# A change to a kernel

A Trainium2 kernel in raw Bass. Each change is traced through the code before it is run; then its result is given, and at the end why.

## The inputs

From the reference program:

~~~python
kernel_name = 'mk_seq_postln_d1_jaxref_r8_f4a712'
_drawn_inputs = setup_inputs
def setup_inputs(seed: int=0):
    np.random.seed(seed)
    _w = jnp.asarray
    def _L0_attn_setup():
        import jax, jax.numpy as jnp
        import numpy as np
        B, T, DM = (2, 256, 128)
        DH = 128
        NH = DM // DH
        ROTARY_BASE = 10000.0
        def fractional_rope(x, base):
            dh = x.shape[-1]
            rot, skip = jnp.split(x, 2, axis=-1)
            width = rot.shape[-1]
            half = width // 2
            t = rot.shape[-2]
            positions = jnp.arange(t)[:, None]
            dims = jnp.arange(half)
            ang_freqs = jnp.power(base, -dims / half)[None, :]
            radians = positions * ang_freqs
            cos = jnp.cos(radians).astype(x.dtype)
            sin = jnp.sin(radians).astype(x.dtype)
            even, odd = jnp.split(rot, 2, axis=-1)
            r_even = even * cos - odd * sin
            r_odd = even * sin + odd * cos
            return jnp.concatenate([r_even, r_odd, skip], axis=-1)
        key = jax.random.key(seed)
        ks = jax.random.split(key, 5)
        scale = (1.0 / DM) ** 0.5
        x = jax.random.normal(ks[0], (B, T, DM), dtype=jnp.float32)
        wq = jax.random.normal(ks[1], (NH, DM, DH), dtype=jnp.float32) * scale
        wk = jax.random.normal(ks[2], (NH, DM, DH), dtype=jnp.float32) * scale
        wv = jax.random.normal(ks[3], (NH, DM, DH), dtype=jnp.float32) * scale
        wo = jax.random.normal(ks[4], (NH * DH, DM), dtype=jnp.float32) * (1.0 / (NH * DH)) ** 0.5
        return {'x': x, 'wq': wq, 'wk': wk, 'wv': wv, 'wo': wo}
    _L0_attn_in = _L0_attn_setup()
    def _L0_ffn_setup():
        import jax, jax.numpy as jnp
        import numpy as np
        def _binarize(w):
            alpha = jax.lax.stop_gradient(jnp.mean(jnp.abs(w), axis=1, keepdims=True))
            bw = alpha * jnp.sign(w)
            return w + jax.lax.stop_gradient(bw - w)
        key = jax.random.key(seed)
        k1, k2, k3, k4, k5 = jax.random.split(key, 5)
        D, H = (128, 512)
        x = jax.random.normal(k1, (64, 196, D), dtype=jnp.float32)
        w1 = jax.random.normal(k2, (H, D), dtype=jnp.float32) * 0.02
        b1 = jax.random.normal(k3, (H,), dtype=jnp.float32) * 0.02
        w2 = jax.random.normal(k4, (D, H), dtype=jnp.float32) * 0.02
        b2 = jax.random.normal(k5, (D,), dtype=jnp.float32) * 0.02
        return {'x': x, 'w1': w1, 'b1': b1, 'w2': w2, 'b2': b2}
    _L0_ffn_in = _L0_ffn_setup()
    _d = {'L0_attn_x': _L0_attn_in['x'], 'L0_attn_wq': _L0_attn_in['wq'], 'L0_attn_wk': _L0_attn_in['wk'], 'L0_attn_wv': _L0_attn_in['wv'], 'L0_attn_wo': _L0_attn_in['wo'], 'L0_ffn_w1': _L0_ffn_in['w1'], 'L0_ffn_b1': _L0_ffn_in['b1'], 'L0_ffn_w2': _L0_ffn_in['w2'], 'L0_ffn_b2': _L0_ffn_in['b2']}
    _x0 = _d['L0_attn_x']
    _d['L0_attn_x'] = jax.random.normal(jax.random.fold_in(jax.random.key(seed), 1), (8, 1024, 128), dtype=_x0.dtype)
    del _x0
    return _d
def setup_inputs(seed=0):
    import zlib
    import numpy as np
    out = dict(_drawn_inputs(seed))
    spreads = {}
    factors = {'L0_attn_wq': 6.157, 'L0_attn_wk': 6.087, 'L0_ffn_b1': 8.0, 'L0_ffn_b2': 2.786}
    for name, (base, spread) in spreads.items():
        noise = np.random.default_rng([zlib.crc32(name.encode()), seed]).standard_normal(out[name].shape)
        drawn = base * np.exp(spread * noise) if base else spread * noise
        out[name] = jnp.asarray(drawn.astype(out[name].dtype))
    for name, factor in factors.items():
        out[name] = (out[name] * factor).astype(out[name].dtype)
    return out
~~~

## The kernel

This version passes the check below. Parts that the changes do not touch are left out, as marked.

~~~python
import numpy as np
import concourse.bass as bass
from concourse import mybir
from contextlib import ExitStack
F32 = mybir.dt.float32
F32R = mybir.dt.float32r
BF16 = mybir.dt.bfloat16
ALU = mybir.AluOpType
ACT = mybir.ActivationFunctionType
AX = mybir.AxisListType
LN_EPS = 1e-5
MASKED = -1e30
def attention_ffn_kernel(nc, x, wq, wk, wv, wo, w1, b1, w2, b2, cos_t, sin_t, out):
    B, T, D = x.shape
    H = w1.shape[0]
    P = 128
    NT = T // P
    NF = H // P
    BANK = 512
    TG = BANK // P
    NG = NT // TG
    ROT = D // 2
    BLK = 32
    NB = P // BLK
    QK = 2 * D
    GROUPS = (range(0, 4), range(4, NT))
    SPOT = {r: (g, rows[-1] - r) for g, rows in enumerate(GROUPS) for r in rows}
    SQUARES = [TG * rows[-1] + 1 for rows in GROUPS]
    GROUP_IN = 16 * NB * NB
    LN_STEPS = 8
    LN2_STEPS = 9
    LAST = B - 1
    LATE = GROUPS[1]
    SHARED = (LAST - 2, LAST - 1)
    BY_PE = {rc: n + 1 for n, rc in enumerate((r, c) for c in (0, LAST) for r in LATE)}
    ctx = ExitStack()
    with ctx:
        def sb(name, shape, dt=F32):
            return ctx.enter_context(nc.sbuf_tensor(name, shape, dt))
        def sem(name):
            return ctx.enter_context(nc.semaphore(name))
        ident = sb("ident", [P, P])
# ... lines 43 to 45 left out
        sin_sb = sb("sin_sb", [P, NT, ROT])
# ... lines 47 to 57 left out
        xT = sb("xT", [P, T])
        xT_hi = sb("xT_hi", [P, T], F32R)
        xT_lo = sb("xT_lo", [P, T], F32R)
# ... lines 61 to 65 left out
        xa = [sb(f"xa{i}", [P, NT, D]) for i in range(2)]
# ... lines 67 to 93 left out
        pairs = [ctx.enter_context(nc.psum_tensor(f"pair{i}", [P, 2 * BANK], F32)) for i in range(3)]
        banks = [ctx.enter_context(nc.psum_tensor(f"bank{i}", [P, BANK], F32)) for i in range(2)]
        pair_of, bank_of = {}, {}
        s_wvo_in, s_wq_in, s_wk_in, s_table_in, s_ffn_in = (
            sem(n) for n in ("s_wvo_in", "s_wq_in", "s_wk_in", "s_table_in", "s_ffn_in"))
        s_bias_in = sem("s_bias_in")
        s_xq_in = sem("s_xq_in")
        s_x0_in = [sem(f"s_x0_in{h}") for h in range(NG)]
        s_xa_in, s_stored = ([sem(f"{n}{i}") for i in range(2)] for n in ("s_xa_in", "s_stored"))
# ... lines 103 to 107 left out
        def sems(name, n):
            return [sem(f"{name}{i}") for i in range(n)]
        s_qk, s_qkT, s_score, s_px, s_attn = (
            sems("s_qk", NG), sems("s_qkT", 4), sems("s_score", NT), sems("s_px", NT), sems("s_attn", NG))
        s_x1T, s_up, s_down, s_yTok = sems("s_x1T", NG), sems("s_up", NF), sems("s_down", NG), sems("s_yTok", NG)
        s_xT_hi, s_tok, s_qkT_hi, s_exp, s_pxT = (
            sems("s_xT_hi", NG), sems("s_tok", NG), sems("s_qkT_hi", 4), sems("s_exp", NT), sems("s_pxT", NG))
        s_x1T_hi, s_gelu, s_hid_hi, s_yT = sems("s_x1T_hi", NG), sems("s_gelu", NF), sems("s_hid_hi", NF), sems("s_yT", NG)
        s_xT, s_rot_mul, s_qkT_lo, s_max, s_turned = (
            sems("s_xT", NG), sems("s_rot_mul", NG), sems("s_qkT_lo", 4), sems("s_max", NT), sems("s_turned", NT))
        s_rinv, s_res1, s_stat1, s_x1, s_x1T_lo = (
            sems("s_rinv", NG), sems("s_res1", NT), sems("s_stat1", NG), sems("s_x1", NG), sems("s_x1T_lo", NG))
# ... lines 120 to 124 left out
        s_xT_lo, s_rot_add, s_hid_lo, s_ln1, s_ln2 = (
            sems("s_xT_lo", NG), sems("s_rot_add", NG), sems("s_hid_lo", NF), sems("s_ln1", NG), sem("s_ln2"))
        def half(h):
            return slice(h * BANK, (h + 1) * BANK)
        def tiles(h):
            return range(TG * h, TG * (h + 1))
        def by_squares(r, c):
            return sum((r, i) not in BY_PE for i in range(c + 1))
        def carried(g, c):
            return (16 * NB if g == 0 else GROUP_IN) * by_squares(GROUPS[g][-1], c)
        def squares(r, first, last):
            return slice(SPOT[r][1] + TG * first, SPOT[r][1] + TG * last + 1, TG)
        def columns(r):
            first = BANK - (r + 1) * P // 2 if r == TG else 0
            return first, first + (r + 1) * P
        def live(c):
            return 0 <= c < B
        def tokens_of(c):
            return x[c].rearrange("(n p) d -> p n d", p=P)
        low_dram = nc.dram_tensor("low_squares", (P, NB, SQUARES[0], BLK), F32, kind="Internal").ap()
        block = ctx.enter_context(nc.Block())
        @block.sync
        def _(sp):
            def stripe(c, n):
                return (xq[n * BLK:(n + 1) * BLK, :].rearrange("j (m i) -> j m i", i=BLK),
                        x[c].rearrange("(m j) d -> j m d", j=BLK)[:, :, n * BLK:(n + 1) * BLK])
            sp.dma_start(xa[0][:, 0:TG, :], tokens_of(0)[:, 0:TG, :]).then_inc(s_x0_in[0], 16)
            sp.dma_start(w_raw[:, D:2 * D], wk[0]).then_inc(s_wk_in, 16)
            for n in range(NB):
                sp.dma_start(*stripe(1, n)).then_inc(s_xq_in, 16)
            sp.dma_start(wv_sb, wv[0]).then_inc(s_wvo_in, 16)
            sp.dma_start(wo_sb, wo).then_inc(s_wvo_in, 16)
            sp.dma_start(w1_sb, w1.rearrange("(p f) d -> p f d", f=NF)).then_inc(s_ffn_in, 16)
            sp.dma_start(w2_sb, w2).then_inc(s_ffn_in, 16)
            sp.dma_start(b1_sb[:, :], b1.rearrange("(p f) -> p f", f=NF)).then_inc(s_bias_in, 16)
            sp.dma_start(b2_sb[:, :], b2.rearrange("(p a) -> p a", a=1)).then_inc(s_bias_in, 16)
            def stripes(c):
                for h in range(NG):
                    sp.wait_ge(s_xT[h], c)
                for n in range(NB):
                    sp.dma_start(*stripe(c, n)).then_inc(s_xq_in, 16)
            def tokens(c):
                if c > 1:
                    sp.wait_ge(s_res1[NT - 1], c - 1)
                sp.dma_start(xa[c % 2][:, :, :], tokens_of(c)).then_inc(s_xa_in[c % 2], 16)
            def carry(g, c):
                if by_squares(GROUPS[g][-1], c) == 1:
                    sp.wait_ge(s_const, 5 + 4)
                sp.wait_ge(s_turned[GROUPS[g][-1]], by_squares(GROUPS[g][-1], c))
                if c > 0:
                    sp.wait_ge(s_px[GROUPS[g][-1]], c)
                for n in range(NB):
                    for k in range(NB):
                        sp.dma_start(probT[g][k * BLK:(k + 1) * BLK, n, :, :],
                                     turned[g][n * BLK:(n + 1) * BLK, k, :, :]).then_inc(s_probT_in[g], 16)
            def low_out(c):
                if c == 0:
                    sp.wait_ge(s_const, 5 + 4)
                else:
                    sp.wait_ge(s_probT_in[0], carried(0, c - 1))
                sp.wait_ge(s_turned[GROUPS[0][-1]], c + 1)
                sp.dma_start(low_dram, turned[0][:, :, :, :]).then_inc(s_low_out, 16)
            def low_in(c):
                sp.wait_ge(s_low_out, 16 * (c + 1))
                if c > 0:
                    sp.wait_ge(s_px[GROUPS[0][-1]], c)
                blocks = low_dram.rearrange("(n j) k m i -> k j n (m i)", j=BLK)
                for k in range(NB):
                    sp.dma_start(probT[0][k * BLK:(k + 1) * BLK, :, :, :].rearrange("j n m i -> j n (m i)"), blocks[k]
                                 ).then_inc(s_probT_in[0], 16)
            def store(c):
                sp.wait_ge(s_y, c + 1)
                if c in SHARED:
                    sp.wait_ge(s_y_pool, 1 + SHARED.index(c))
                sp.dma_start(out[c].rearrange("(n p) d -> p n d", p=P), res2[c % 2][:, :, :]).then_inc(s_stored[c % 2], 16)
            def store_half(h, c):
                sp.wait_ge(s_y_act, h + 1)
                sp.wait_ge(s_y_dve, h + 1)
                ts = slice(TG * h, TG * (h + 1))
                sp.dma_start(out[c].rearrange("(n p) d -> p n d", p=P)[:, ts, :], res2[c % 2][:, ts, :]
                             ).then_inc(s_stored[c % 2], 16)
            stripes(2)
            low_out(0)
            low_in(0)
            stripes(3)
            tokens(1)
            stripes(B - 4)
            low_out(1)
            low_in(1)
            carry(1, 1)
            tokens(2)
            stripes(B - 3)
            low_out(2)
            low_in(2)
            carry(1, 2)
            stripes(B - 2)
            tokens(3)
            low_out(3)
            low_in(3)
# ... lines 224 to 252 left out
        def _(pool):
            pool.memset(ident[:, :], 0.0).then_inc(s_const, 1)
            pool.wait_ge(s_const, 1)
            pool.affine_select(out=ident[:, :], in_=ident[:, :], compare_op=ALU.not_equal, fill=1.0,
# ... lines 257 to 267 left out
                def after(n):
                    pool.wait_ge(done, before + n)
# ... lines 270 to 277 left out
                pool.tensor_scalar(part, m2, 1.0 / D, LN_EPS, ALU.mult, ALU.add).then_inc(done, 1)
                after(4)
                pool.tensor_tensor(square, semi, semi, ALU.mult).then_inc(done, 1)
                after(6)
                pool.tensor_tensor(part, part, square, ALU.add).then_inc(done, 1)
                after(7)
                pool.tensor_tensor(rstd, part, minus_half[:, ts], ALU.pow).then_inc(done, 1)
            def xT_low(h, c):
                pool.wait_ge(s_xT_hi[h], c + 1)
                if c > 0:
                    pool.wait_ge(s_qk[h], c)
                pool.tensor_tensor(xT_lo[:, half(h)], xT[:, half(h)], xT_hi[:, half(h)].bitcast(F32),
                                   ALU.subtract).then_inc(s_xT_lo[h], 1)
            def rotation_sum(h, c):
                pool.wait_ge(s_rot_mul[h], c + 1)
                if c > 0:
                    pool.wait_ge(s_qkT[2 * h + 1], c)
                four = tok[:, TG * h:TG * (h + 1), :].rearrange("p n (j d) -> p n j d", d=D)
                pool.tensor_tensor(four[:, :, :, 0:ROT], rot_cos[:, h, :, :, :], rot_sin[:, h, :, :, :],
                                   ALU.add).then_inc(s_rot_add[h], 1)
            def first_factors(h, c):
                pool.wait_ge(s_stat1[h], c + 1)
                norm_factors(stat1, ln1, slice(TG * h, TG * (h + 1)), s_ln1[h], LN_STEPS * c, 1.0)
            def second_factors(c):
                pool.wait_ge(s_stat2[0], c + 1)
                pool.wait_ge(s_stat2[1], c + 1)
                if c > 0:
                    pool.wait_ge(s_y, c)
                norm_factors(stat2, ln2, slice(0, NT), s_ln2, LN2_STEPS * c, -1.0)
                pool.wait_ge(s_ln2, LN2_STEPS * c + LN_STEPS)
                pool.tensor_tensor(ln2[:, 6, :], ln2[:, 2, :], ln2[:, 7, :], ALU.mult).then_inc(s_ln2, 1)
            def first_rstd(h, c):
                ts = slice(TG * h, TG * (h + 1))
                pool.wait_ge(s_ln1[h], LN_STEPS * c + 3)
                pool.tensor_tensor(ln1[:, 7, ts], ln1[:, 5, ts], minus_half[:, ts], ALU.pow).then_inc(s_ln1[h], 1)
            def second_rstd(h, c):
                ts = slice(TG * h, TG * (h + 1))
                pool.wait_ge(s_ln2_end[h], 3)
                pool.tensor_tensor(ln2[:, 7, ts], ln2[:, 5, ts], minus_half[:, ts], ALU.pow).then_inc(s_ln2_end[h], 1)
                pool.wait_ge(s_ln2_end[h], 4)
                pool.tensor_tensor(ln2[:, 6, ts], ln2[:, 4, ts], ln2[:, 7, ts], ALU.mult).then_inc(s_ln2_end[h], 1)
            def second_norm(t, c):
                if t == TG:
                    pool.wait_ge(s_ln2, LN2_STEPS * (c + 1))
                ins = pool.tensor_scalar(res2[c % 2][:, t, :], res2[c % 2][:, t, :], ln2[:, 7, t:t + 1], ln2[:, 6, t:t + 1],
                                         ALU.mult, ALU.add)
                if t == NT - 1:
                    ins.then_inc(s_y_pool, 1)
            def hidden_low(j, c):
                pool.wait_ge(s_hid_hi[j], c + 1)
                if c > 0:
                    pool.wait_ge(s_down[NG - 1], c)
                pool.tensor_tensor(hid_lo[:, j, :], hid[:, j, :], hid_hi[:, j, :].bitcast(F32),
                                   ALU.subtract).then_inc(s_hid_lo[j], 1)
            xT_low(0, 1)
            xT_low(1, 1)
            rotation_sum(0, 1)
            rotation_sum(1, 1)
            xT_low(0, 2)
            xT_low(1, 2)
            rotation_sum(0, 2)
            xT_low(0, 3)
            xT_low(1, 3)
            first_factors(0, 0)
            rotation_sum(1, 2)
# ... lines 343 to 421 left out
        def _(pe):
            def keep_warm(n):
                for _ in range(n):
                    pe.matmul(pairs[2][:, 0:BANK], warm[:, 0:P], warm[:, :], start=True, stop=True)
            pe.wait_ge(s_warm, 1)
            keep_warm(8)
            pe.wait_ge(s_const, 2)
            def wait_freed(task, i, c):
                if task == "score":
                    pe.wait_ge(s_exp[i], c + 1)
                if task == "x0T":
                    pe.wait_ge(s_xT_lo[i], 1)
                if task == "wvo":
                    pe.wait_ge(s_prep, 2)
                if task == "qk":
                    pe.wait_ge(s_tok[i], c + 1)
                if task == "up":
                    pe.wait_ge(s_gelu[i], c + 1)
                if task == "up_half":
                    h, q = divmod(i, 2)
                    for j in (2 * q, 2 * q + 1):
                        pe.wait_ge(s_hid_lo[j], c + 1 + h)
                if task == "rowT":
                    pe.wait_ge(s_rowT_act, BY_PE[i, c])
                    pe.wait_ge(s_rowT_dve, BY_PE[i, c])
                if task == "px":
                    pe.wait_ge(s_pxT[i], c + 1)
                if task == "attn":
                    pe.wait_ge(s_res1[TG * i + TG - 1], c + 1)
                if task == "down":
                    pe.wait_ge(s_yT[i], c + 1)
# ... lines 453 to 458 left out
                if task == "yTok":
                    pe.wait_ge(s_res2[i], c + 1)
            def next_pair(*task):
                pair_of[task] = pairs[len(pair_of) % len(pairs)]
                if len(pair_of) > len(pairs):
                    wait_freed(*list(pair_of)[-1 - len(pairs)])
                return pair_of[task]
            def next_bank(*task):
                bank_of[task] = banks[len(bank_of) % len(banks)]
                if len(bank_of) > len(banks):
                    wait_freed(*list(bank_of)[-1 - len(banks)])
                return bank_of[task]
            def turn_x0(h):
                pe.wait_ge(s_x0_in[h], 16)
                dst = next_bank("x0T", h, 0)
                for t in range(TG):
                    ins = pe.transpose(dst[:, t * P:(t + 1) * P], xa[0][:, TG * h + t, :], ident[:, :])
                ins.then_inc(s_xT[h], 1)
            def setup_turn_wv():
                pe.wait_ge(s_wvo_in, 32)
                pe.transpose(next_bank("wvo", 0, 0)[:, 0:P], wv_sb, ident[:, :]).then_inc(s_prep_pe, 1)
            def setup_wvo():
                pe.wait_ge(s_prep, 1)
                pe.matmul(bank_of["wvo", 0, 0][:, P:P + D], wvT, wo_sb, start=True, stop=True).then_inc(s_prep_pe, 1)
            def fill(n):
                if len(pair_of) >= len(pairs):
                    wait_freed(*list(pair_of)[-len(pairs)])
                for _ in range(n):
                    pe.matmul(pairs[len(pair_of) % len(pairs)][:, 0:BANK], warm[:, 0:P], warm[:, :], start=True, stop=True)
            def setup_turn_sgn1():
                pe.wait_ge(s_signs, 1)
                dst = next_bank("sgn", 0, 0)
                for f in range(NF):
                    ins = pe.transpose(dst[:, f * P:(f + 1) * P], sgn1[:, f, :], ident[:, :])
                ins.then_inc(s_signs_pe, 1)
            def setup_turn_sgn2():
                pe.wait_ge(s_signs, 2)
                dst = next_bank("sgn", 1, 0)
                blocks = sgn2.rearrange("d (p f) -> d f p", f=NF)
                for f in range(NF):
                    ins = pe.transpose(dst[:, f * P:(f + 1) * P], blocks[:, f, :], ident[:, :])
                ins.then_inc(s_signs_pe, 1)
            def scores(r, c):
                for n in (0, 1) if r < TG else (2, 3):
                    pe.wait_ge(s_qkT_lo[n], c + 1)
                dst = next_pair("score", r, c)
                me = slice(r * P, (r + 1) * P)
                parts = [(qkT_hi, qkT_hi), (qkT_hi, qkT_lo), (qkT_lo, qkT_hi)]
                first, last = columns(r)
                for lo, hi in ((first, min(last, BANK)), (BANK, last)):
                    if lo >= hi:
                        continue
                    for n, (qp, kp) in enumerate(parts):
                        ins = pe.matmul(dst[:, lo:hi], qp[:, 0, me], kp[:, 1, lo - first:hi - first],
                                        start=n == 0, stop=n == 2)
                ins.then_inc(s_score[r], 1)
            def weigh_group(g, first, last, c):
                rows = GROUPS[g]
                if first == 0:
# ... lines 518 to 520 left out
                    elif g == 0:
                        pe.wait_ge(s_xa_in[c % 2], 16 * ((c + 1) // 2))
                    pe.wait_ge(s_probT_in[g], carried(g, c))
                    next_bank("px", g, c)
# ... lines 525 to 542 left out
            def project_out(h, c):
                if c == 0 and h == 0:
                    pe.wait_ge(s_prep, 2)
                pe.wait_ge(s_pxT[h], c + 1)
                dst = next_bank("attn", h, c)
                for t in range(TG):
                    ins = pe.matmul(dst[:, t * D:(t + 1) * D], pxT[:, TG * (h + 1) - 1 - t, :], wvo[:, :], start=True, stop=True)
                ins.then_inc(s_attn[h], 1)
            def turn_x1(h, c):
                pe.wait_ge(s_x1[h], c + 1)
                dst = next_bank("x1T", h, c)
                for t in range(TG):
                    ins = pe.transpose(dst[:, t * P:(t + 1) * P], x1[c % 2][:, TG * h + t, :], ident[:, :])
                ins.then_inc(s_x1T[h], 1)
            def up(j, c):
# ... lines 558 to 566 left out
                ins.then_inc(s_up[j], 1)
            def project(h, c):
                pe.wait_ge(s_xT_lo[h], c + 1)
                if c == 0 and h == 0:
                    pe.wait_ge(s_wqk, 2)
                dst = next_pair("qk", h, c)
                for n in range(TG):
                    me = slice((TG * h + n) * P, (TG * h + n + 1) * P)
                    cols = slice(n * QK, (n + 1) * QK)
                    pe.matmul(dst[:, cols], xT_hi[:, me], w_hi[:, :], start=True, stop=False)
                    pe.matmul(dst[:, cols], xT_hi[:, me], w_lo[:, :], start=False, stop=False)
                    ins = pe.matmul(dst[:, cols], xT_lo[:, me], w_hi[:, :], start=False, stop=True)
                ins.then_inc(s_qk[h], 1)
            def turn_qk(n, c):
                pe.wait_ge(s_rot_add[n // 2], c + 1)
                pe.wait_ge(s_tok[n // 2], c + 1)
                dst = next_bank("qkT", n, c)
                for t in range(TG):
                    ins = pe.transpose(dst[:, t * P:(t + 1) * P],
                                       tok[:, TG * (n // 2) + t, (n % 2) * D:(n % 2 + 1) * D], ident[:, :])
                ins.then_inc(s_qkT[n], 1)
            def down(h, c):
                dst = next_bank("down", h, c)
                for j in range(NF):
                    pe.wait_ge(s_hid_lo[j], c + 1)
                    pe.matmul(dst[:, :], sgn2T[:, j, :], hid_hi[:, j, half(h)], start=j == 0, stop=False)
                    ins = pe.matmul(dst[:, :], sgn2T[:, j, :], hid_lo[:, j, half(h)], start=False, stop=j == NF - 1)
                ins.then_inc(s_down[h], 1)
            def turn_row(r, c):
                pe.wait_ge(s_exp[r], c + 1)
                dst = next_pair("rowT", r, c)
                for j in range(r + 1):
                    ins = pe.transpose(dst[:, j * P:(j + 1) * P], prob[r % 3][:, j * P:(j + 1) * P], ident[:, :])
                ins.then_inc(s_rowT, 1)
            def up_half(h, q, c):
                pe.wait_ge(s_x1T_lo[h], c + 1)
                dst = next_pair("up_half", 2 * h + q, c)
                for k in range(2):
                    j = 2 * q + k
                    pe.matmul(dst[:, half(k)], sgn1T[:, j, :], x1T_hi[:, half(h)], start=True, stop=False)
                    ins = pe.matmul(dst[:, half(k)], sgn1T[:, j, :], x1T_lo[:, half(h)], start=False, stop=True)
                ins.then_inc(s_up[2 * h + q], 1)
            def down_quarter(j, h, c):
                if j == 0:
                    next_bank("down", h, c)
                dst = bank_of["down", h, c]
                pe.wait_ge(s_hid_lo[j], c + 1 + h)
                pe.matmul(dst[:, :], sgn2T[:, j, :], hid_hi[:, j, half(h)], start=j == 0, stop=False)
                ins = pe.matmul(dst[:, :], sgn2T[:, j, :], hid_lo[:, j, half(h)], start=False, stop=j == NF - 1)
                if j == NF - 1:
                    ins.then_inc(s_down[h], 1)
            def turn_y(h, c):
                pe.wait_ge(s_yT[h], c + 1)
                dst = next_bank("yTok", h, c)
                for t in range(TG):
                    me = slice((TG * h + t) * P, (TG * h + t + 1) * P)
                    ins = pe.transpose(dst[:, t * P:(t + 1) * P], yT[:, me], ident[:, :])
                ins.then_inc(s_yTok[h], 1)
            turn_x0(0)
            turn_x0(1)
            keep_warm(4)
            project(0, 0)
            project(1, 0)
            keep_warm(3)
            turn_qk(0, 0)
            turn_qk(1, 0)
            keep_warm(6)
            setup_turn_wv()
            scores(0, 0)
            scores(1, 0)
            fill(2)
            turn_qk(2, 0)
            scores(2, 0)
            scores(3, 0)
            setup_wvo()
            project(0, 1)
            turn_qk(3, 0)
            project(1, 1)
            setup_turn_sgn1()
            setup_turn_sgn2()
            scores(4, 0)
            scores(5, 0)
            scores(6, 0)
            scores(7, 0)
            turn_qk(0, 1)
# ... lines 652 to 882 left out
            turn_y(0, B - 1)
            down_quarter(2, 1, B - 1)
            down_quarter(3, 1, B - 1)
            turn_y(1, B - 1)
        @block.scalar
        def _(act):
            act.dma_start(w_raw[:, 0:D], wq[0]).then_inc(s_wq_in, 16)
            act.dma_start(xa[0][:, TG:NT, :], tokens_of(0)[:, TG:NT, :]).then_inc(s_x0_in[1], 16)
            act.dma_start(cos_sb[:, :, :], cos_t).then_inc(s_table_in, 16)
            act.dma_start(sin_sb[:, :, :], sin_t).then_inc(s_table_in, 16)
            def exponentials(r, c):
                act.wait_ge(s_max[r], c + 1)
                if c > 0 and r % TG == 0:
                    act.wait_ge(s_rinv[r // TG], c)
                if r >= 3 or c > 0:
                    last = (r - 3, c) if r >= 3 else ((6, 7, 5)[r], c - 1)
                    if last in BY_PE:
                        act.wait_ge(s_rowT, BY_PE[last])
                    else:
                        act.wait_ge(s_turned[last[0]], by_squares(*last))
                act.activation(prob[r % 3][:, 0:(r + 1) * P], pair_of["score", r, c][:, slice(*columns(r))], ACT.Exp,
                               scale=-1.0, bias=negmax[:, r:r + 1], accum_out=rowsum[:, r:r + 1]).then_inc(s_exp[r], 1)
            def setup_signs():
                act.wait_ge(s_ffn_in, 16 * 2)
                act.activation(sgn1, w1_sb, ACT.Sign).then_inc(s_signs, 1)
                act.activation(sgn2, w2_sb, ACT.Sign).then_inc(s_signs, 1)
            def setup_magnitudes():
                act.wait_ge(s_ffn_in, 16 * 2)
                for f in range(NF):
                    act.activation(magnitude[:, 0, f * D:(f + 1) * D], w1_sb[:, f, :], ACT.Abs, scale=1.0 / D,
                                   accum_out=alpha1[:, f:f + 1])
                act.activation(magnitude[:, 1, :], w2_sb, ACT.Abs, scale=1.0 / H, accum_out=alpha2[:, 0:1]).then_inc(s_sums, 1)
            def setup_weights():
                act.wait_ge(s_bias_in, 16 * 2)
                act.wait_ge(s_signs_pe, 1)
                act.activation(sgn1T[:, :, :].rearrange("p f m -> p (f m)"), bank_of["sgn", 0, 0][:, :], ACT.Copy)
                act.wait_ge(s_signs_pe, 2)
                act.wait_ge(s_sums, 2)
                act.activation(sgn2T[:, :, :].rearrange("p f m -> p (f m)"), bank_of["sgn", 1, 0][:, :], ACT.Copy
                               ).then_inc(s_weights, 1)
            def xT_high(h, c):
                act.wait_ge(s_xT[h], c + 1)
                if c > 0:
                    act.wait_ge(s_qk[h], c)
                src = bank_of["x0T", h, 0][:, :] if c == 0 else xT[:, half(h)]
                act.activation(xT_hi[:, half(h)], src, ACT.Copy).then_inc(s_xT_hi[h], 1)
            def tok_copy(h, c):
                act.wait_ge(s_rot_mul[h], c + 1)
                if c > 0:
                    act.wait_ge(s_qkT[2 * h + 1], c)
                act.activation(tok[:, TG * h:TG * (h + 1), :].rearrange("p n (j d) -> p n j d", d=D)[:, :, :, ROT:D],
                               pair_of["qk", h, c][:, :].rearrange("p (n j d) -> p n j d", j=2, d=D)[:, :, :, ROT:D],
                               ACT.Copy).then_inc(s_tok[h], 1)
            def pxT_copy(h, c):
                act.wait_ge(s_px[TG * h + TG - 1], c + 1)
                if c > 0:
                    act.wait_ge(s_attn[h], c)
                act.activation(pxT[:, TG * h:TG * (h + 1), :].rearrange("p n c -> p (n c)"), bank_of["px", h, c][:, :],
                               ACT.Copy).then_inc(s_pxT[h], 1)
            def qkT_high(n, c):
                act.wait_ge(s_qkT[n], c + 1)
                if c > 0 and n == 0:
                    act.wait_ge(s_score[NT - 1], c)
                act.activation(qkT_hi[:, n % 2, half(n // 2)], bank_of["qkT", n, c][:, :], ACT.Copy).then_inc(s_qkT_hi[n], 1)
            def x1T_high(h, c):
                act.wait_ge(s_x1T[h], c + 1)
                if c > 0:
                    act.wait_ge(s_up[NF - 1], c)
                act.activation(x1T_hi[:, half(h)], bank_of["x1T", h, c][:, :], ACT.Copy).then_inc(s_x1T_hi[h], 1)
            def gelu(j, c):
                act.wait_ge(s_up[j], c + 1)
                if c > 0:
                    act.wait_ge(s_hid_lo[j], c)
                act.activation(hid[:, j, :], pair_of["up", j, c][:, :], ACT.Gelu, bias=b1_sb[:, j:j + 1],
                               scale=alpha1[:, j:j + 1]).then_inc(s_gelu[j], 1)
            def hidden_high(j, c):
                act.wait_ge(s_gelu[j], c + 1)
                if c > 0:
                    act.wait_ge(s_down[NG - 1], c)
                act.activation(hid_hi[:, j, :], hid[:, j, :], ACT.Copy).then_inc(s_hid_hi[j], 1)
            def gelu_half(h, j, c):
                act.wait_ge(s_up[2 * h + j // 2], c + 1)
                mine = pair_of["up_half", 2 * h + j // 2, c][:, half(j % 2)]
                act.activation(mine, mine, ACT.Gelu, bias=b1_sb[:, j:j + 1], scale=alpha1[:, j:j + 1]
                               ).then_inc(s_gelu[j], 1)
            def hidden_high_half(h, j, c):
                act.wait_ge(s_gelu[j], c + 1 + h)
                act.wait_ge(s_down[NG - 1], c)
                act.activation(hid_hi[:, j, half(h)], pair_of["up_half", 2 * h + j // 2, c][:, half(j % 2)],
                               ACT.Copy).then_inc(s_hid_hi[j], 1)
            def y_half(h, c):
                act.wait_ge(s_down[h], c + 1)
                if c > 0:
                    act.wait_ge(s_yTok[h], c)
                act.activation(yT[:, half(h)], bank_of["down", h, c][:, :], ACT.Identity, bias=b2_sb[:, 0:1],
                               scale=alpha2[:, 0:1]).then_inc(s_yT[h], 1)
# ... lines 979 to 989 left out
            def row_copy(r, c):
                g = SPOT[r][0]
                act.wait_ge(s_rowT, BY_PE[r, c])
                if c > 0:
                    act.wait_ge(s_px[NT - 1], c)
                act.activation(probT[g][:, :, squares(r, 0, TG - 1), :].rearrange("p n m j -> p m n j"),
                               pair_of["rowT", r, c][:, 0:BANK].rearrange("p (m n j) -> p m n j", n=NB, j=BLK),
                               ACT.Copy).then_inc(s_rowT_act, 1)
            xT_high(0, 0)
            xT_high(1, 0)
            tok_copy(0, 0)
            qkT_high(0, 0)
            qkT_high(1, 0)
            tok_copy(1, 0)
            xT_high(0, 1)
            setup_signs()
            exponentials(0, 0)
            exponentials(1, 0)
            xT_high(1, 1)
            exponentials(2, 0)
            exponentials(3, 0)
            qkT_high(2, 0)
            qkT_high(3, 0)
            setup_magnitudes()
            tok_copy(0, 1)
            tok_copy(1, 1)
            exponentials(4, 0)
            setup_weights()
# ... lines 1018 to 1307 left out
        def _(dve):
            def setup_wvT():
                dve.wait_ge(s_prep_pe, 1)
                dve.tensor_copy(wvT, bank_of["wvo", 0, 0][:, 0:P]).then_inc(s_prep, 1)
            def setup_wqk():
                q_part = w_raw[:, 0:D]
                dve.wait_ge(s_wq_in, 16)
                dve.tensor_scalar(q_part, q_part, 1.0 / D, None, ALU.mult).then_inc(s_sums, 1)
                dve.wait_ge(s_wk_in, 16)
                dve.wait_ge(s_sums, 1)
                dve.tensor_copy(w_hi[:, :], w_raw).then_inc(s_wqk, 1)
                dve.wait_ge(s_wqk, 1)
                dve.tensor_tensor(w_lo[:, :], w_raw, w_hi[:, :].bitcast(F32),
                                  ALU.subtract).then_inc(s_wqk, 1)
            def setup_wvo():
                dve.wait_ge(s_prep_pe, 2)
                dve.tensor_copy(wvo[:, :], bank_of["wvo", 0, 0][:, P:P + D]).then_inc(s_prep, 1)
            def row_max(r, c):
                dve.wait_ge(s_score[r], c + 1)
                if r == 0 and c == 0:
                    dve.wait_ge(s_const, 5)
                mine = pair_of["score", r, c][:, slice(*columns(r))]
                dve.tensor_tensor_reduce(mine, mine, mask_row[:, T - (r + 1) * P:T], -1.0, -MASKED, ALU.add, ALU.min,
                                         negmax[:, r:r + 1]).then_inc(s_max[r], 1)
            def turn_row(r, c):
                dve.wait_ge(s_exp[r], c + 1)
                if r == GROUPS[0][0] and c > 0:
                    dve.wait_ge(s_low_out, 16 * c)
                if r == GROUPS[1][0] and by_squares(r, c) > 1:
                    dve.wait_ge(s_probT_in[1], carried(1, c - 1))
                g = SPOT[r][0]
                dve.transpose(turned[g][:, :, squares(r, 0, r), :].rearrange("p k m j -> p m k j"),
                              prob[r % 3][:, 0:(r + 1) * P].rearrange("p (m k j) -> p m k j", k=NB, j=BLK)
                              ).then_inc(s_turned[r], 1)
            def reciprocals(h, c):
                rows = slice(TG * h, TG * (h + 1))
                dve.wait_ge(s_exp[TG * h + TG - 1], c + 1)
                if c > 0:
                    dve.wait_ge(s_res1[TG * h + TG - 1], c)
                dve.reciprocal(rinv[:, rows], rowsum[:, rows]).then_inc(s_rinv[h], 1)
            def residual1(r, c):
                if r % TG == 0:
                    dve.wait_ge(s_rinv[r // TG], c + 1)
                    dve.wait_ge(s_attn[r // TG], c + 1)
                    if c > 0:
                        dve.wait_ge(s_x1[r // TG], c)
                me = slice((r % TG) * D, (r % TG + 1) * D)
                dve.scalar_tensor_tensor(res1[:, r, :], bank_of["attn", r // TG, c][:, me], rinv[:, r:r + 1],
                                         xa[c % 2][:, r, :], ALU.mult, ALU.add).then_inc(s_res1[r], 1)
            def statistics1(r, c):
                dve.wait_ge(s_res1[r], c + 1)
                ins = dve.bn_stats(stat1[:, r, :], res1[:, r, :])
                if r % TG == TG - 1:
                    ins.then_inc(s_stat1[r // TG], 1)
            def first_norm(t, c):
                if t % TG == 0:
                    dve.wait_ge(s_ln1[t // TG], LN_STEPS * c + (4 if c == LAST else LN_STEPS))
                    if c > 1:
                        dve.wait_ge(s_res2[t // TG], c - 1)
                ins = dve.tensor_scalar(x1[c % 2][:, t, :], res1[:, t, :], ln1[:, 2, t:t + 1], ln1[:, 7, t:t + 1],
                                        ALU.subtract, ALU.mult)
                if t % TG == TG - 1:
                    ins.then_inc(s_x1[t // TG], 1)
            def row_copy(r, c):
                g = SPOT[r][0]
                dve.wait_ge(s_rowT, BY_PE[r, c])
                if c > 0:
                    dve.wait_ge(s_px[NT - 1], c)
                dve.tensor_copy(probT[g][:, :, squares(r, TG, r), :].rearrange("p n m j -> p m n j"),
                                pair_of["rowT", r, c][:, BANK:(r + 1) * P].rearrange("p (m n j) -> p m n j", n=NB, j=BLK)
                                ).then_inc(s_rowT_dve, 1)
            def hidden_high_half(h, j, c):
                dve.wait_ge(s_gelu[j], c + 1 + h)
                dve.wait_ge(s_down[NG - 1], c)
                dve.tensor_copy(hid_hi[:, j, half(h)], pair_of["up_half", 2 * h + j // 2, c][:, half(j % 2)]
                                ).then_inc(s_hid_hi[j], 1)
            def hidden_low_half(h, j, c):
                dve.wait_ge(s_hid_hi[j], c + 1 + h)
                dve.tensor_tensor(hid_lo[:, j, half(h)], pair_of["up_half", 2 * h + j // 2, c][:, half(j % 2)],
                                  hid_hi[:, j, half(h)].bitcast(F32), ALU.subtract).then_inc(s_hid_lo[j], 1)
            def means(stat, ln, h, done, before):
                ts = slice(TG * h, TG * (h + 1))
                for t in tiles(h):
                    ins = dve.bn_aggr(ln[:, 2:4, t], stat[:, t, :])
                ins.then_inc(done, 1)
                dve.wait_ge(done, before + 1)
                dve.tensor_scalar(ln[:, 4, ts], ln[:, 2, ts], -1.0, None, ALU.mult).then_inc(done, 1)
                dve.tensor_scalar(ln[:, 5, ts], ln[:, 3, ts], LN_EPS, None, ALU.add).then_inc(done, 1)
            def first_means(h, c):
                dve.wait_ge(s_stat1[h], c + 1)
                if h == 0:
                    dve.wait_ge(s_x1[NG - 1], c)
                dve.wait_ge(s_ln1[h], LN_STEPS * c)
                means(stat1, ln1, h, s_ln1[h], LN_STEPS * c)
            def second_means(h, c):
                dve.wait_ge(s_stat2[h], c + 1)
                if h == 0:
                    dve.wait_ge(s_y, c)
                    dve.wait_ge(s_y_pool, len(SHARED))
                    dve.wait_ge(s_ln2, LN2_STEPS * c)
                means(stat2, ln2, h, s_ln2_end[h], 0)
            def second_norm(t, c):
                if t % TG == 2:
                    dve.wait_ge(s_ln2_end[t // TG], 5)
                ins = dve.tensor_scalar(res2[c % 2][:, t, :], res2[c % 2][:, t, :], ln2[:, 7, t:t + 1], ln2[:, 6, t:t + 1],
                                        ALU.mult, ALU.add)
                if t % TG == 3:
                    ins.then_inc(s_y_dve, 1)
            def x1T_low(h, c):
                dve.wait_ge(s_x1T_hi[h], c + 1)
                dve.tensor_tensor(x1T_lo[:, half(h)], bank_of["x1T", h, c][:, :], x1T_hi[:, half(h)].bitcast(F32),
                                  ALU.subtract).then_inc(s_x1T_lo[h], 1)
            def residual2(h, c):
                dve.wait_ge(s_yTok[h], c + 1)
                if h == 0 and c > 1:
                    dve.wait_ge(s_stored[c % 2], 16 * (c // 2))
                dve.tensor_tensor(res2[c % 2][:, TG * h:TG * (h + 1), :],
                                  bank_of["yTok", h, c][:, :].rearrange("p (n d) -> p n d", d=D),
                                  x1[c % 2][:, TG * h:TG * (h + 1), :], ALU.add).then_inc(s_res2[h], 1)
            def statistics2(h, c):
                dve.wait_ge(s_res2[h], c + 1)
                if h == 0 and c > 0:
                    dve.wait_ge(s_ln2, LN2_STEPS * c)
                for t in tiles(h):
                    ins = dve.bn_stats(stat2[:, t, :], res2[c % 2][:, t, :])
                ins.then_inc(s_stat2[h], 1)
            def x_squares(h, c):
                if h == 0:
                    dve.wait_ge(s_xq_in, 16 * NB * c)
                if c > 1:
                    dve.wait_ge(s_xT_lo[h], c)
                dve.transpose(xT[:, half(h)], xq[:, half(h)]).then_inc(s_xT[h], 1)
            def first_rotation_sum(h):
                dve.wait_ge(s_rot_mul[h], 1)
                four = tok[:, TG * h:TG * (h + 1), :].rearrange("p n (j d) -> p n j d", d=D)
                dve.tensor_tensor(four[:, :, :, 0:ROT], rot_cos[:, h, :, :, :], rot_sin[:, h, :, :, :],
                                  ALU.add).then_inc(s_rot_add[h], 1)
            def x0T_low(h):
                dve.wait_ge(s_xT_hi[h], 1)
                dve.tensor_tensor(xT_lo[:, half(h)], bank_of["x0T", h, 0][:, :], xT_hi[:, half(h)].bitcast(F32),
                                  ALU.subtract).then_inc(s_xT_lo[h], 1)
            def rotate(h, c):
                if c == 0 and h == 0:
                    dve.wait_ge(s_table_in, 32)
                dve.wait_ge(s_qk[h], c + 1)
                if c > 0:
                    dve.wait_ge(s_rot_add[h], c)
                rows = slice(TG * h, TG * (h + 1))
                def both(table):
                    return table.unsqueeze(2).broadcast_to([P, TG, 2, table.shape[-1]])
                turning = pair_of["qk", h, c][:, :].rearrange("p (n j d) -> p n j d", j=2, d=D)[:, :, :, 0:ROT]
                dve.tensor_tensor(rot_cos[:, h, :, :, :], turning, both(cos_sb[:, rows, :]), ALU.mult)
                dve.tensor_tensor(rot_sin[:, h, :, :, 0:BLK], turning[:, :, :, BLK:ROT], both(sin_sb[:, rows, 0:BLK]),
                                  ALU.mult)
                dve.tensor_tensor(rot_sin[:, h, :, :, BLK:ROT], turning[:, :, :, 0:BLK], both(sin_sb[:, rows, BLK:ROT]),
                                  ALU.mult).then_inc(s_rot_mul[h], 1)
            def qkT_low(n, c):
                dve.wait_ge(s_qkT_hi[n], c + 1)
                dve.tensor_tensor(qkT_lo[:, n % 2, half(n // 2)], bank_of["qkT", n, c][:, :],
                                  qkT_hi[:, n % 2, half(n // 2)].bitcast(F32), ALU.subtract).then_inc(s_qkT_lo[n], 1)
            dve.memset(warm[:, :], 0.0).then_inc(s_warm, 1)
            setup_wqk()
            x0T_low(0)
            x0T_low(1)
            rotate(0, 0)
            first_rotation_sum(0)
            rotate(1, 0)
            x_squares(0, 1)
            qkT_low(0, 0)
            qkT_low(1, 0)
            first_rotation_sum(1)
            setup_wvT()
            row_max(0, 0)
            row_max(1, 0)
            x_squares(1, 1)
            turn_row(0, 0)
            row_max(2, 0)
            row_max(3, 0)
            setup_wvo()
            turn_row(1, 0)
            turn_row(2, 0)
            turn_row(3, 0)
            qkT_low(2, 0)
            qkT_low(3, 0)
# ... lines 1492 to 1939 left out
def rotation_tables(T, D, base=10000.0):
    P = 128
    half = D // 4
    freqs = np.power(np.float32(base), -np.arange(half, dtype=np.float32) / np.float32(half), dtype=np.float32)
    radians = np.arange(T, dtype=np.float32)[:, None] * freqs[None, :]
    cos, sin = np.cos(radians), np.sin(radians)
    tables = []
    for halves in ((cos, cos), (-sin, sin)):
        rows = np.concatenate(halves, axis=1).reshape(T // P, P, 2 * half)
        tables.append(np.ascontiguousarray(rows.transpose(1, 0, 2)))
    return tables
_INS = ['L0_attn_x', 'L0_attn_wq', 'L0_attn_wk', 'L0_attn_wv', 'L0_attn_wo',
        'L0_ffn_w1', 'L0_ffn_b1', 'L0_ffn_w2', 'L0_ffn_b2']
def kernel(**inputs):
# ... lines 1954 to 1959 left out
    for name, a in given.items():
        arrays[f"in_{name}_dram"] = a
        args.append(nc.dram_tensor(f"in_{name}_dram", a.shape, mybir.dt.from_np(a.dtype), kind="ExternalInput").ap())
    shape = given['L0_attn_x'].shape
    args.append(nc.dram_tensor("out_0_dram", shape, F32, kind="ExternalOutput").ap())
# ... lines 1965 to 1968 left out
~~~

## The check

Each version is built for the chip and then run in the instruction-level simulator with its race detector on. The run must end, and the outputs must be finite and agree with the reference within bounds. A version can fail by a data race, a semaphore race, a deadlock, NaN or inf, wrong values, a read of memory that it has not written, or a refusal by the build. The simulator fills memory that was never written with NaN and refuses most reads of bytes that still belong to an earlier tile. The race detector takes semaphore waits and drains, with what follows from them, as order. Queue order serves between TensorE's matmuls and transposes, except in the row-tile case below; on another engine it does not order a compute instruction's write after an earlier compute instruction's read, whatever the distance. It also counts as data races, when nothing orders them, two engines on one PSUM bank and 32-partition quadrant, reads included; two matmuls from different row tiles of one tiling mode into one bank and quadrant; and two Pool instructions in which different Q7 cores both read or both write the same 16 partitions, the cores being counted from each operand's start partition. A wait on an engine's compute instruction covers its earlier compute instructions. Most reads of SBUF or PSUM bytes last written under another tensor's name are refused, padding included.

## Change 1, to the kernel above

~~~diff
--- before.py
+++ after.py
@@ -150,8 +150,8 @@
                         x[c].rearrange("(m j) d -> j m d", j=BLK)[:, :, n * BLK:(n + 1) * BLK])
             sp.dma_start(xa[0][:, 0:TG, :], tokens_of(0)[:, 0:TG, :]).then_inc(s_x0_in[0], 16)
             sp.dma_start(w_raw[:, D:2 * D], wk[0]).then_inc(s_wk_in, 16)
-            for n in range(NB):
-                sp.dma_start(*stripe(1, n)).then_inc(s_xq_in, 16)
+            sp.dma_start(sin_sb[:, :, :], sin_t).then_inc(s_table_in, 16)
+            sp.dma_start(xa[1][:, :, :], tokens_of(1)).then_inc(s_xa_in[1], 16)
             sp.dma_start(wv_sb, wv[0]).then_inc(s_wvo_in, 16)
             sp.dma_start(wo_sb, wo).then_inc(s_wvo_in, 16)
             sp.dma_start(w1_sb, w1.rearrange("(p f) d -> p f d", f=NF)).then_inc(s_ffn_in, 16)
@@ -159,13 +159,13 @@
             sp.dma_start(b1_sb[:, :], b1.rearrange("(p f) -> p f", f=NF)).then_inc(s_bias_in, 16)
             sp.dma_start(b2_sb[:, :], b2.rearrange("(p a) -> p a", a=1)).then_inc(s_bias_in, 16)
             def stripes(c):
-                for h in range(NG):
-                    sp.wait_ge(s_xT[h], c)
+                if c > 2:
+                    for h in range(NG):
+                        sp.wait_ge(s_xT[h], c)
                 for n in range(NB):
                     sp.dma_start(*stripe(c, n)).then_inc(s_xq_in, 16)
             def tokens(c):
-                if c > 1:
-                    sp.wait_ge(s_res1[NT - 1], c - 1)
+                sp.wait_ge(s_res1[NT - 1], c - 1)
                 sp.dma_start(xa[c % 2][:, :, :], tokens_of(c)).then_inc(s_xa_in[c % 2], 16)
             def carry(g, c):
                 if by_squares(GROUPS[g][-1], c) == 1:
@@ -207,7 +207,6 @@
             low_out(0)
             low_in(0)
             stripes(3)
-            tokens(1)
             stripes(B - 4)
             low_out(1)
             low_in(1)
@@ -284,8 +283,7 @@
                 pool.tensor_tensor(rstd, part, minus_half[:, ts], ALU.pow).then_inc(done, 1)
             def xT_low(h, c):
                 pool.wait_ge(s_xT_hi[h], c + 1)
-                if c > 0:
-                    pool.wait_ge(s_qk[h], c)
+                pool.wait_ge(s_qk[h], c)
                 pool.tensor_tensor(xT_lo[:, half(h)], xT[:, half(h)], xT_hi[:, half(h)].bitcast(F32),
                                    ALU.subtract).then_inc(s_xT_lo[h], 1)
             def rotation_sum(h, c):
@@ -329,8 +327,6 @@
                     pool.wait_ge(s_down[NG - 1], c)
                 pool.tensor_tensor(hid_lo[:, j, :], hid[:, j, :], hid_hi[:, j, :].bitcast(F32),
                                    ALU.subtract).then_inc(s_hid_lo[j], 1)
-            xT_low(0, 1)
-            xT_low(1, 1)
             rotation_sum(0, 1)
             rotation_sum(1, 1)
             xT_low(0, 2)
@@ -431,6 +427,9 @@
                     pe.wait_ge(s_exp[i], c + 1)
                 if task == "x0T":
                     pe.wait_ge(s_xT_lo[i], 1)
+                if task == "xbT":
+                    for h in range(NG):
+                        pe.wait_ge(s_xT_lo[h], c + 1)
                 if task == "wvo":
                     pe.wait_ge(s_prep, 2)
                 if task == "qk":
@@ -473,6 +472,14 @@
                 dst = next_bank("x0T", h, 0)
                 for t in range(TG):
                     ins = pe.transpose(dst[:, t * P:(t + 1) * P], xa[0][:, TG * h + t, :], ident[:, :])
+                ins.then_inc(s_xT[h], 1)
+            def turn_x_early(h):
+                if h == 0:
+                    pe.wait_ge(s_xa_in[1], 16)
+                    next_pair("xbT", 0, 1)
+                dst = pair_of["xbT", 0, 1]
+                for t in tiles(h):
+                    ins = pe.transpose(dst[:, t * P:(t + 1) * P], xa[1][:, t, :], ident[:, :])
                 ins.then_inc(s_xT[h], 1)
             def setup_turn_wv():
                 pe.wait_ge(s_wvo_in, 32)
@@ -627,11 +634,12 @@
             keep_warm(4)
             project(0, 0)
             project(1, 0)
-            keep_warm(3)
+            turn_x_early(0)
             turn_qk(0, 0)
             turn_qk(1, 0)
-            keep_warm(6)
+            turn_x_early(1)
             setup_turn_wv()
+            project(0, 1)
             scores(0, 0)
             scores(1, 0)
             fill(2)
@@ -639,7 +647,6 @@
             scores(2, 0)
             scores(3, 0)
             setup_wvo()
-            project(0, 1)
             turn_qk(3, 0)
             project(1, 1)
             setup_turn_sgn1()
@@ -889,7 +896,6 @@
             act.dma_start(w_raw[:, 0:D], wq[0]).then_inc(s_wq_in, 16)
             act.dma_start(xa[0][:, TG:NT, :], tokens_of(0)[:, TG:NT, :]).then_inc(s_x0_in[1], 16)
             act.dma_start(cos_sb[:, :, :], cos_t).then_inc(s_table_in, 16)
-            act.dma_start(sin_sb[:, :, :], sin_t).then_inc(s_table_in, 16)
             def exponentials(r, c):
                 act.wait_ge(s_max[r], c + 1)
                 if c > 0 and r % TG == 0:
@@ -924,7 +930,12 @@
                 act.wait_ge(s_xT[h], c + 1)
                 if c > 0:
                     act.wait_ge(s_qk[h], c)
-                src = bank_of["x0T", h, 0][:, :] if c == 0 else xT[:, half(h)]
+                if c == 0:
+                    src = bank_of["x0T", h, 0][:, :]
+                elif c == 1:
+                    src = pair_of["xbT", 0, 1][:, half(h)]
+                else:
+                    src = xT[:, half(h)]
                 act.activation(xT_hi[:, half(h)], src, ACT.Copy).then_inc(s_xT_hi[h], 1)
             def tok_copy(h, c):
                 act.wait_ge(s_rot_mul[h], c + 1)
@@ -1433,8 +1444,8 @@
                 ins.then_inc(s_stat2[h], 1)
             def x_squares(h, c):
                 if h == 0:
-                    dve.wait_ge(s_xq_in, 16 * NB * c)
-                if c > 1:
+                    dve.wait_ge(s_xq_in, 16 * NB * (c - 1))
+                if c > 2:
                     dve.wait_ge(s_xT_lo[h], c)
                 dve.transpose(xT[:, half(h)], xq[:, half(h)]).then_inc(s_xT[h], 1)
             def first_rotation_sum(h):
@@ -1442,9 +1453,12 @@
                 four = tok[:, TG * h:TG * (h + 1), :].rearrange("p n (j d) -> p n j d", d=D)
                 dve.tensor_tensor(four[:, :, :, 0:ROT], rot_cos[:, h, :, :, :], rot_sin[:, h, :, :, :],
                                   ALU.add).then_inc(s_rot_add[h], 1)
-            def x0T_low(h):
-                dve.wait_ge(s_xT_hi[h], 1)
-                dve.tensor_tensor(xT_lo[:, half(h)], bank_of["x0T", h, 0][:, :], xT_hi[:, half(h)].bitcast(F32),
+            def xT_low_early(h, c):
+                dve.wait_ge(s_xT_hi[h], c + 1)
+                if c > 0:
+                    dve.wait_ge(s_qk[h], c)
+                src = bank_of["x0T", h, 0][:, :] if c == 0 else pair_of["xbT", 0, 1][:, half(h)]
+                dve.tensor_tensor(xT_lo[:, half(h)], src, xT_hi[:, half(h)].bitcast(F32),
                                   ALU.subtract).then_inc(s_xT_lo[h], 1)
             def rotate(h, c):
                 if c == 0 and h == 0:
@@ -1467,19 +1481,19 @@
                                   qkT_hi[:, n % 2, half(n // 2)].bitcast(F32), ALU.subtract).then_inc(s_qkT_lo[n], 1)
             dve.memset(warm[:, :], 0.0).then_inc(s_warm, 1)
             setup_wqk()
-            x0T_low(0)
-            x0T_low(1)
+            xT_low_early(0, 0)
+            xT_low_early(1, 0)
             rotate(0, 0)
             first_rotation_sum(0)
             rotate(1, 0)
-            x_squares(0, 1)
+            xT_low_early(0, 1)
             qkT_low(0, 0)
             qkT_low(1, 0)
             first_rotation_sum(1)
             setup_wvT()
             row_max(0, 0)
             row_max(1, 0)
-            x_squares(1, 1)
+            xT_low_early(1, 1)
             turn_row(0, 0)
             row_max(2, 0)
             row_max(3, 0)
~~~

### Trace

1. The hunks in order.
 - SP prologue: the four `stripe(1, n)` loads go. `sin_sb` (`s_table_in`) and `xa[1]` (`s_xa_in[1]`) load instead.
 - `stripes(c)`: the `s_xT` waits apply only for c > 2. `tokens(c)`: its guard is dropped, and `tokens(1)` is dropped from the SP list.
 - Pool: the guard in `xT_low` is dropped, and the calls `xT_low(0, 1)` and `xT_low(1, 1)` go.
 - PE: a new task `"xbT"` in `wait_freed`, and a new `turn_x_early` writing a pair. Two `keep_warm` calls are replaced by it. `project(0, 1)` moves before `scores(0, 0)`.
 - ACT: the `sin_sb` DMA is gone. `xT_high(h, 1)` reads `pair_of["xbT", 0, 1]`.
 - DVE: the `x_squares` counts shift by one. `x0T_low` becomes `xT_low_early(h, c)`, called for c = 0 and c = 1, the latter in place of `x_squares(h, 1)`.

2. Tables. `rotate(0, 0)` waits `s_table_in >= 32`. The increments are 16 from ACT's `cos_sb` and 16 from SP's `sin_sb`, total 32. The wait needs the full total, so no mixture of partial counts can meet it. The Trainium skill page on DMA says that only the full 16 of each transfer means landed; 32 of 32 covers both.

3. `xa[1]`. The one early load gives `s_xa_in[1]` = 16. `weigh_group` for g = 0 waits `16 * ((c + 1) // 2)`, which is 16 for c = 1. `turn_x_early(0)` waits `s_xa_in[1] >= 16` before its transposes, and `turn_x_early(1)` follows on PE. For `tokens(3)` the wait is `s_res1[7] >= 2`, after `residual1` of c = 1. Its writes are after both kinds of reader: the transposes precede the c = 1 attention through `s_xT`. Closed.

4. `xq` counts. `stripes(2)` now fills `xq` for the first time with no waits, and no reader of `xq` for c = 1 remains. It raises `s_xq_in` to 16*4 = 64. `x_squares(0, 2)` waits 16*4*(2-1) = 64. `stripes(3)` waits `s_xT[h] >= 3`: two PE increments (c = 0, 1) and one from `x_squares(h, 2)`. The last, `x_squares(0, 7)`, waits 384, and stripes 2 to 7 give 6*64 = 384. The counts agree.

5. `xT` writes: `x_squares(h, 2)` is now the first write of `xT`, so no earlier reader needs a wait. For c = 3 it waits `s_xT_lo[h] >= 3`, met by Pool's `xT_low(h, 2)` after two from DVE. Closed.

6. PSUM pair assignment. `next_pair` inserts first, then waits if the length exceeds 3, on `list(pair_of)[-4]`. In PE order:
 - `project(0, 0)`: entry 0, pair0, no wait.
 - `project(1, 0)`: entry 1, pair1, no wait.
 - `turn_x_early(0)`: entry 2, pair2, length 3, no wait. Earlier `keep_warm` writes to pair2 are PE's own, in queue order.
 - `project(0, 1)`: entry 3, pair0, frees entry 0 `("qk", 0, 0)`, wait `s_tok[0] >= 1`.
 - `scores(0, 0)`: entry 4, pair1, frees entry 1 `("qk", 1, 0)`, wait `s_tok[1] >= 1`.
 - `scores(1, 0)`: entry 5, pair2, frees entry 2 `("xbT", 0, 1)`.
 For entry 2 the code is `for h in range(NG): pe.wait_ge(s_xT_lo[h], c + 1)` with c = 1: both `s_xT_lo[0] >= 2` and `s_xT_lo[1] >= 2`.

7. Bank conflict inside pair2? `turn_x_early(1)` writes columns 512 to 1023, while ACT's `xT_high(0, 1)` and DVE's `xT_low_early(0, 1)` read columns 0 to 511. A pair is two 2 KiB banks, so the banks differ. ACT reads half 0 before DVE does, by `s_xT_hi[0] >= 2`. No collision here.

8. Can `project(0, 1)` get its operands? It waits `s_xT_lo[0] >= 2`. DVE's `xT_low_early(0, 1)` stands right after `rotate(1, 0)` and needs `s_xT_hi[0] >= 2` and `s_qk[0] >= 1`. ACT's `xT_high(0, 1)` stands after `tok_copy(1, 0)`, before `setup_signs()`, and needs `s_xT[0] >= 2` from `turn_x_early(0)` and `s_qk[0] >= 1`. All these come before any score is needed. ACT's `qkT_high(0, 0)` needs `turn_qk(0, 0)`, which on PE follows `turn_x_early(0)`; that waits only on a DMA. The first half gets through.

9. Can `scores(1, 0)` get past its wait for `s_xT_lo[1] >= 2`? The first increment is `xT_low_early(1, 0)`. The second is `xT_low_early(1, 1)`, and DVE's list reads `row_max(0, 0)`, `row_max(1, 0)`, `xT_low_early(1, 1)`. `row_max(1, 0)` waits `s_score[1] >= 1`. That increment is at the end of `scores(1, 0)` on PE, behind the very wait in question. PE waits for DVE's later instruction, and DVE is held at `row_max(1, 0)` for PE's.

10. Is there another source for the second increment? Pool's `xT_low(1, 2)` needs `s_xT_hi[1] >= 3`, hence `xT_high(1, 2)` on ACT. ACT stands at `exponentials(1, 0)`, waiting for `s_max[1] >= 1`, which is `row_max(1, 0)`. Even `xT_high(1, 1)`, which `xT_low_early(1, 1)` needs through `s_xT_hi[1] >= 2`, stands after `exponentials(1, 0)` in ACT's list. So there is a second cycle through ACT. Nothing else increments `s_xT_lo[1]`.

11. Did the passing order have this? There entry 2 was `("score", 0, 0)` and `scores(1, 0)` took pair0, waiting for `s_tok[0]`. The early pair entry and the moved `project(0, 1)` shift it onto the `xbT` slot. The wait is new.

12. Anything before that point that fails? `xT_low_early(0, 1)` overwrites `xT_lo` half 0 after `s_qk[0] >= 1`, covering `project(0, 0)`. `xT_high(0, 1)` has the same wait, and the DVE reader of the old `xT_hi` half 0 is ordered through `s_qk[0]`, since `project(0, 0)` waits `s_xT_lo[0] >= 1`. `tok` and the banks are unchanged. No earlier fault appears.

13. Weighing: the cycle PE `scores(1, 0)` → DVE `xT_low_early(1, 1)` → `row_max(1, 0)` → PE `scores(1, 0)` holds on every schedule, at the start of the program, entirely in printed lines. The forecast is that the run stops with PE, DVE and ACT waiting for one another.

Verdict before the run: it deadlocks (chance of passing: 2 in 100).

### Result

The version deadlocked.

~~~text
DeadlockException: Deadlock detected!
simulate(): machine quiescent with 19 timeline(s) still parked — deadlock:
  Core 0: DVE waits for PE, PE waits for PL, PL waits for DVE.
  Core 0: DVE is stuck at I-3603 (CustomDveAnt, kernel.py:1341): s_score1 (Sem132) is 0 and must be >= 1. PE I-935 (Matmult, kernel.py:519) would add 1, but comes 2 instructions after I-933, where PE is stuck; 7 more instructions would add to it.
  Core 
~~~

## Trying a fix

Steps 6 and 9 found it: DVE's wait for `s_score1` >= 1 is `row_max(1, 0)`, and PE at I-933 is `scores(1, 0)`, held on the `xbT` slot. The message is cut. `project(0, 1)` must claim its pair later; swapping only the xT halves leaves its own slot unfreeable.

~~~diff
--- before.py
+++ after.py
@@ -640,5 +640,4 @@
             turn_x_early(1)
             setup_turn_wv()
-            project(0, 1)
             scores(0, 0)
             scores(1, 0)
@@ -648,4 +647,5 @@
             scores(3, 0)
             setup_wvo()
+            project(0, 1)
             turn_qk(3, 0)
             project(1, 1)
~~~

For its slot `scores(1, 0)` then waits only for `s_tok[1]` >= 1. `fill(2)` and `scores(2, 0)` inherit the `xbT` slot, whose last reader precedes `row_max(2, 0)` and `exponentials(2, 0)`. The early claim would also have held `fill(2)` on `s_tok[0]` >= 2, which ACT reaches only after `exponentials(3, 0)`; that goes too. `project(0, 1)` again frees `("score", 1, 0)`. The risk is a left-out line that relies on fixed pairs, since all later tasks shift by one pair; it looks small. Chance of passing: 86 in 100.

The patched version passed the check.

The pass confirms that claiming the pair later, alone, frees the run, and that the shifted pairs hold in the simulator; it was not run on a chip. The block at `fill(2)` follows from the printed lines, untested alone. The patch cures the fault and adds no wait call; moving the claim only changes which earlier task each claim waits for. It gives up the early `project(0, 1)` but keeps the early turns. Claiming right after `scores(1, 0)` may be another place. `project(1, 1)` would then wait for `s_tok[0]` >= 2, which rests on where the left-out DVE lines put `rotate(0, 1)`.

## Why change 1 failed

A wait for a slot can be met only if the increments that it counts need nothing from the waiting instruction or from work queued behind it. Each such increment, and all that it waits for in turn on any engine, must stand ahead of whatever needs those results. The rule comes from the in-order lists and the rotation in `next_pair`. Before the change, `scores(1, 0)` was entry 3 on pair0, and for its slot waited only on `s_tok[0] >= 1`. The Trainium skill's hang guide names unsatisfiable waits as a cause, so a chip would hang too.

The trace in hindsight. The forecast was right. Step 9 decided it, on the slot count in step 6. Step 10 is false in "Nothing else increments `s_xT_lo[1]`": Pool's printed `xT_low(1, 3)` does too, though it stands behind `xT_low(1, 2)`. Step 10 also left out that Pool stops earlier, at `rotation_sum(0, 1)`, which needs DVE's later `rotate(0, 1)`: likely the Pool link in the message. The trace stopped at the first cycle and missed the one at `fill(2)`. The count in step 4 for `x_squares(0, 7)` rested on left-out calls. The failing run settled nothing on the later stripes; the patched version's pass shows that they complete.

To carry over. When a new task enters a rotating PSUM slot list or an existing one moves, renumber the slots, then follow each reuse wait back through its increments, their own waits and the in-order lists that they stand in. None of these may lead back to the waiting instruction or to work queued behind it.
